# A change to a kernel

A Trainium2 kernel in raw Bass. Each change is traced through the code before it is run; then its result is given, and at the end why.

## The inputs

From the reference program:

~~~python
kernel_name = 'mk_flamingo_gated_d1_seqx_r4_f09ae3'
~~~

The reference program's inputs, by name, type and shape:

~~~text
x: float32 [8, 256, 256]
ctx_1024: float32 [8, 77, 256]
mask_BxS2_bf0: bool [8, 77]
g_xattn: float32 [1]
g_ffn: float32 [1]
L0_xattn_Wq: float32 [256, 256]
L0_xattn_bq: float32 [256]
L0_xattn_Wk: float32 [256, 256]
L0_xattn_bk: float32 [256]
L0_xattn_Wv: float32 [256, 256]
L0_xattn_bv: float32 [256]
L0_xattn_Wo: float32 [256, 256]
L0_xattn_bo: float32 [256]
L0_ffn_gate_w: float32 [8, 256]
L0_ffn_W1: float32 [8, 256, 1024]
L0_ffn_b1: float32 [8, 1024]
L0_ffn_W2: float32 [8, 1024, 256]
L0_ffn_b2: float32 [8, 256]
L0_ffn_sW1: float32 [256, 1024]
L0_ffn_sb1: float32 [1024]
L0_ffn_sW2: float32 [1024, 256]
L0_ffn_sb2: float32 [256]
~~~

## The kernel

This version passes the check below. Parts that the changes do not touch are left out, as marked.

~~~python
from contextlib import ExitStack
import concourse.bass as bass
from concourse import mybir
F32 = mybir.dt.float32
F32R = mybir.dt.float32r
BF16 = mybir.dt.bfloat16
I32 = mybir.dt.int32
U8 = mybir.dt.uint8
ALU = mybir.AluOpType
ACT = mybir.ActivationFunctionType
AX_X = mybir.AxisListType.X
P = 128
EPS = 1e-5
MASKED = -4e30
FAR = 99.0
def each(engine, first, end, body):
    if end - first == 1:
        body(first)
    elif end > first:
        with engine.Fori(first, end) as i:
            body(i)
# ... lines 22 to 32 left out
):
    B, SQ, D = x.shape
    SK = ctx.shape[1]
    H = 16
    DH = D // H
    E, _, F = W1.shape
    NT = B * SQ // P
    TB = SQ // P
    C = D // P
    FC = F // P
    HC = H // C
    CTX = B * SK
    SCALE = float(DH) ** -0.5
    HK = H * SK
    CHUNKS, NPAIR = [], 0
    for j in range(0, HK, P):
        h0, h1 = j // SK, (min(j + P, HK) - 1) // SK + 1
        CHUNKS.append((h0, h1, NPAIR, min(P, HK - j)))
# ... lines 51 to 56 stand in the diff
    NA = NT // 2
    NB = NT - NA
    NR = (TOP * NT * P + E * (P - 1)) // P
    TILES = NA + NR + NB
    R0, R1 = NA, NA + NR
    PH = E + 2
    rows = nc.dram_tensor("routed_x", (NR * P, D), F32, kind="Internal").ap()
    routed_y = nc.dram_tensor("routed_y", (NR * P, D), F32, kind="Internal").ap()
    x_v = x.rearrange("b (j p) d -> p (b j) d", p=P)
    out_v = out.rearrange("b (j p) d -> p (b j) d", p=P)
    ctx_v = ctx.rearrange("b k d -> (b k) d")
    rows_v = rows.rearrange("(t p) d -> t p d", p=P)
    y_v = routed_y.rearrange("(t p) d -> t p d", p=P)
    chunked = lambda w: w.rearrange("(c p) n -> p c n", p=P)
    W1_v = W1.rearrange("e (c p) f -> e p c f", p=P)
    W2_v = W2.rearrange("e (c p) h -> e p c h", p=P)
    with ExitStack() as stack:
        def sb(name, shape, dt=F32, where=stack):
            return where.enter_context(nc.sbuf_tensor(name, shape, dt))
        def sem(name):
            return stack.enter_context(nc.semaphore(name))
        xres = sb("xres", [P, NT, D])
# ... lines 79 to 86 left out
        ident = sb("ident", [P, P])
        ones = sb("ones", [P, P], BF16)
        before = sb("before", [P, P], BF16)
# ... lines 90 to 92 left out
        zeros = sb("zeros", [P, D])
        zeros_bf = sb("zeros_bf", [1, H * (DH + 1)], BF16)
        ones_bf = sb("ones_bf", [1, P], BF16)
        eps = sb("eps", [P, 1])
# ... lines 97 to 99 left out
        tgate = sb("tgate", [P, 2])
        logits = sb("logits", [P, NT, E])
        slot = sb("slot", [P, TOP, NT], I32)
        share = sb("share", [P, TOP, NT])
        phase_of = sb("phase_of", [1, TILES], I32)
        first_tile = sb("first_tile", [1, PH], I32)
        first_half = sb("first_half", [1, PH], I32)
# ... lines 107 to 112 left out
        wq, wo = (a(n, [P, C, D]) for n in ("wq", "wo"))
        bqT, bkT = a("bqT", [P, C]), a("bkT", [P, C])
        bv_bc, bo_bc = a("bv_bc", [P, D]), a("bo_bc", [P, D])
        gate_r = a("gate_r", [E, D])
        gateT = a("gateT", [P, C, E])
        headmask = a("headmask", [P, HC])
        mask_u8 = a("mask_u8", [1, CTX], U8)
        mask_bf = a("mask_bf", [1, CTX], BF16)
        NCT = (CTX + P - 1) // P
        front = a("front", [P, NCT * D])
        ctx_r = front[:].rearrange("p (t d) -> p t d", d=D)
        kTh = a("kTh", [P, C, CTX], F32R)
        kTl = a("kTl", [P, C, CTX], F32R)
# ... lines 126 to 132 left out
        early = spread_v[:].rearrange("p b n d -> p (b n d)")
        ctxT = early[:, 0:C * CTX].rearrange("p (c n) -> p c n", c=C)
        wk, wv = (early[:, C * CTX + n * C * D:C * CTX + (n + 1) * C * D].rearrange("p (c n) -> p c n", c=C)
                  for n in range(2))
        stats = a("stats", [P, NT, 6])
        mv = a("mv", [P, NT, 2])
        lnv = a("lnv", [P, NT])
        rstd = a("rstd", [P, NT])
        nw = a("nw", [P, 3, NT])
# ... lines 142 to 161 left out
        yrow = sb("yrow", [P, D])
# ... lines 163 to 165 left out
        tile_i = sb("tile_i", [1, TILES, PH - 1], I32)
        tile_f = sb("tile_f", [1, TILES, PH - 1])
# ... lines 168 to 177 left out
        ebase = sb("ebase", [P, E])
        starts = sb("starts", [1, PH])
        started = sb("started", [1, TILES, PH - 1])
        phase_f = sb("phase_f", [1, TILES])
        onplace = sb("onplace", [P, TOP, NT, E])
        posf = sb("posf", [P, TOP, NT])
        lead = sb("lead", [P, 2, NT])
        half = sb("half", [P, 2, NT])
        ps = stack.enter_context(nc.psum_tensor("ps", [P, 8, 512], F32))
        HG = (6, 6, 4)
        p_s12 = ps[:, 0:2, 0:HG[0] * SK].rearrange("p n (h k) -> p n h k", k=SK)
        p_s3 = ps[:, 2, 0:HG[2] * SK].rearrange("p (h k) -> p h k", k=SK)
        H12 = HG[0] + HG[1]
        score_parts = ((0, 0, 6, 0, 0), (0, 6, 8, 1, 0), (1, 0, 4, 1, 2 * SK), (1, 4, 8, 2, 0))
        part_bank = (3, 4, 3)
        spread_bank = (6, 7, 3, 4, 6, 7, 6, 6)
        p_in = ps[:, 5, 0:D]
# ... lines 195 to 213 stand in the diff
        S = {n: sem(n) for n in names}
        xrow_in = [sem(f"xrow_in{n}") for n in range(2)]
        g_in = [sem(f"g_in{j}") for j in range(NB)]
        block = stack.enter_context(nc.Block())
        def met(engine):
            engine.wait_ge(S["zero_set"], 1)
        @block.sync
        def _(sp):
            sp.dma_start(ctx_r[:, 0:NCT - 1, :],
# ... lines 223 to 238 stand in the diff
            def load_rows(i, parity, kind):
                if not isinstance(i, int) or i >= 2:
                    sp.wait_ge(S["xT_ps"], i - 1)
                if kind == "routed":
                    src = rows_v[bass.ds(i - R0, 1)].rearrange("o p d -> (o p) d")
                else:
                    src = x2[:, bass.ds(i if kind == "early" else i - NR, 1), :].rearrange("p o d -> p (o d)")
                sp.dma_start(xrow[:, parity, :], src).then_inc(xrow_in[parity], 16)
            each(sp, 0, NA, keep_x2)
# ... lines 248 to 253 stand in the diff
            in_pairs(sp, R0, R1, lambda i, parity: load_rows(i, parity, "routed"))
            sp.wait_ge(S["x2_out"], 16 * NT)
            in_pairs(sp, R1, TILES, lambda i, parity: load_rows(i, parity, "late"))
            def store_out(j):
                sp.wait_ge(S["out_ready"], TOP * j + TOP)
                sp.dma_start(out_v[:, bass.ds(2 * j, 2), :], xres[:, bass.ds(2 * j, 2), :]).then_inc(S["out_stored"], 16)
            each(sp, 0, NB - 1, store_out)
            sp.wait_ge(S["y_done"], NT)
            store_out(NB - 1)
            sp.wait_ge(S["out_stored"], 16 * NB)
            sp.wait_ge(S["rows_zeroed"], 16)
        @block.gpsimd
        def _(pool):
            def load_w1(p, src):
                pool.dma_start(stage1[:], src).then_inc(S["stage1_in"], 16)
            def load_w2(p, src):
                pool.dma_start(stage2[:], src).then_inc(S["stage2_in"], 16)
            sW1_v, sW2_v = chunked(sW1), chunked(sW2)
            pool.memset(ident[:], 0.0).then_inc(S["consts"], 1)
            pool.memset(ones[:], 1.0).then_inc(S["consts"], 1)
            pool.memset(before[:], 1.0).then_inc(S["consts"], 1)
            pool.memset(headmask[:], 1.0).then_inc(S["consts"], 1)
            pool.memset(pairmask[:], 1.0).then_inc(S["consts"], 1)
            pool.memset(earlier[:], 1.0).then_inc(S["consts"], 1)
            pool.iota(iota_i[:], pattern=[[1, E]], base=0, channel_multiplier=0).then_inc(S["consts"], 1)
            pool.wait_ge(S["consts"], 7)
            pool.affine_select(out=ident[:], in_=ident[:], compare_op=ALU.not_equal, fill=1.0, base=0,
                               pattern=[[-1, P]], channel_multiplier=1).then_inc(S["consts"], 1)
            pool.affine_select(out=before[:], in_=before[:], compare_op=ALU.is_gt, fill=0.0, base=0,
                               pattern=[[1, P]], channel_multiplier=-1).then_inc(S["consts"], 1)
            pool.affine_select(out=headmask[:], in_=headmask[:], compare_op=ALU.is_ge, fill=0.0, base=0,
                               pattern=[[-DH, HC]], channel_multiplier=1).then_inc(S["consts"], 1)
            for j, (h0, h1, pair, _) in enumerate(CHUNKS):
                m = pairmask[:, pair:pair + h1 - h0]
                ge = pool.affine_select(out=m, in_=m, compare_op=ALU.is_ge, fill=0.0, base=j * P - h0 * SK,
                                        pattern=[[-SK, h1 - h0]], channel_multiplier=1)
            ge.then_inc(S["consts"], 1)
            pool.affine_select(out=earlier[:], in_=earlier[:], compare_op=ALU.is_gt, fill=0.0, base=0,
                               pattern=[[1, E], [-1, E]], channel_multiplier=0).then_inc(S["consts"], 1)
            pool.wait_ge(S["consts"], 12)
            pool.affine_select(out=headmask[:], in_=headmask[:], compare_op=ALU.is_ge, fill=0.0, base=DH - 1,
                               pattern=[[DH, HC]], channel_multiplier=-1).then_inc(S["consts"], 1)
            for j, (h0, h1, pair, _) in enumerate(CHUNKS):
                m = pairmask[:, pair:pair + h1 - h0]
# ... lines 298 to 309 stand in the diff
                    for whole, part in ((kTh, kdh), (kTl, kdl)):
                        pool.tensor_tensor(
                            part[:, b % 2, c, :, :],
                            whole[:, c, b * SK:(b + 1) * SK].bitcast(F32).unsqueeze(1).to_broadcast([P, HC, SK]),
                            headmask[:].unsqueeze(2).to_broadcast([P, HC, SK]), ALU.mult
                        ).then_inc(S["kd_ready"], 1)
            def load_hi1(s, src):
                pool.dma_start(w1h[:, bass.ds(s, 1), :, :].rearrange("p o c f -> p (o c) f"), src
# ... lines 318 to 321 left out
            def split_w1(p, s):
# ... lines 323 to 326 left out
                pool.tensor_tensor(lo, stage1[:], hi.bitcast(F32), ALU.subtract).then_inc(S["split_w1"], 1)
                met(pool)
                pool.wait_ge(S["split_w1"], p + 1)
            def split_w2(p, s):
# ... lines 331 to 333 left out
                pool.tensor_tensor(both[:, :, D:2 * D], stage2[:], both[:, :, 0:D].bitcast(F32),
                                   ALU.subtract).then_inc(S["split_w2"], 1)
                met(pool)
                pool.wait_ge(S["split_w2"], p + 1)
            def load_b1(s, src):
                pool.dma_start(b1bc[:, bass.ds(s, 1), :].rearrange("p o f -> p (o f)"), src).then_inc(S["b1_in"], 16)
            def load_b2(s, src):
                pool.dma_start(b2bc[:, bass.ds(s, 1), :].rearrange("p o f -> p (o f)"), src).then_inc(S["b2_in"], 16)
# ... lines 342 to 353 left out
            pool.wait_ge(S["zero_set"], 1)
# ... lines 355 to 374 left out
            ready_1(1)
            key_diag(4)
            split_w2(1, 1)
            load_w2(2, expert_w2(1))
            ready_2(1)
# ... lines 380 to 386 stand in the diff
            for t in range(NT):
                for k in range(TOP):
                    pool.indirect_dma_start(
                        out=rows, out_offset=bass.IndirectOffsetOnAxis(ap=slot[:, k, t:t + 1], axis=0),
                        in_=x2[:, t, :], in_offset=None).then_inc(S["scattered"], 16)
            def phase(p, s, bias, here, ahead):
                first = pool.value_load(first_tile[0:1, bass.ds(p - 1, 1)], min_val=R0, max_val=R1)
                halves = pool.value_load(first_half[0:1, bass.ds(p - 1, 1)], min_val=2 * R0, max_val=2 * R1)
# ... lines 395 to 410 left out
            pool.wait_ge(S["tables_set"], 1)
# ... lines 412 to 415 left out
            pool.wait_ge(S["y_stored"], 16 * NR)
            for t in range(NT):
                for k in range(TOP):
# ... lines 419 to 421 left out
                    ).then_inc(g_in[t // 2], 16)
        @block.tensor
        def _(pe):
            mm = nc.tensor.matmul
            pe.wait_ge(S["consts"], 8)
            pe.wait_ge(S["ctx_in"], 32)
            for k in range(NCT):
                n = min(P, CTX - k * P)
                dst = ps[:, k, :]
                for c in range(C):
                    last = nc.tensor.transpose(dst[:, c * P:c * P + n], ctx_r[0:n, k, c * P:(c + 1) * P],
                                               ident[0:n, 0:n])
                last.then_inc(S["ctxT_ps"], 1)
# ... lines 435 to 461 stand in the diff
                    last = nc.tensor.transpose(p_x[:, c, :], xrow[:, parity, c * P:(c + 1) * P], ident[:])
                last.then_inc(S["xT_ps"], 1)
            def turn_hidden(i):
                for n in range(2):
                    pe.wait_ge(S["h_act"], 2 * i + n + 1)
                    for c in range(FC // 2):
                        last = nc.tensor.transpose(p_hT[:, n, c, :], hid[:, n, c * P:(c + 1) * P], ident[:])
                    last.then_inc(S["hT_ps"], 1)
            def up(i, p, s):
                pe.wait_ge(S["w1_ready"], p + 1)
                pe.wait_ge(S["xT_lo"], i + 1)
                for n in range(2):
                    if not isinstance(i, int) or i >= 1:
                        pe.wait_ge(S["h_add"], 2 * i - 1 + n)
                    part = lambda w, c: w[:, bass.ds(s, 1), c, n * (F // 2):(n + 1) * (F // 2)].rearrange(
# ... lines 477 to 482 left out
            def down(i, p, s):
# ... lines 484 to 487 left out
                for c in range(FC):
                    part = lambda n: w2hl[:, bass.ds(s, 1), c, 0:n].rearrange("p o f -> p (o f)")
# ... lines 490 to 504 left out
            def scores(t):
# ... lines 506 to 510 left out
                for c, h0, h1, n, col in score_parts:
                    dst = ps[:, n, col:col + (h1 - h0) * SK]
# ... lines 513 to 578 left out
            def step(t):
# ... lines 580 to 619 left out
                    queries(t + 2)
                if ok(t - 1):
                    project(t - 1)
                if known and t == NT:
# ... lines 624 to 642 stand in the diff
            each(pe, 3, NT - 2, step)
            for t in range(NT - 2, NT + 3):
                step(t)
            def places():
                pe.wait_ge(S["chosen_set"], 1)
                mm(p_place, before[:], chosen[:], start=True, stop=False)
                for u in range(NT):
                    last = mm(p_place[:, u + 1:NT + 1, :], ones[:],
                              chosen[:, u:u + 1, :].to_broadcast([P, NT - u, E]), start=False, stop=u == NT - 1)
                last.then_inc(S["rank_ps"], 1)
# ... lines 653 to 659 left out
            def tile(i, parity, now=None, last=None, between=None):
                known = isinstance(i, int)
                turn_hidden(i - 1)
                if not known or i < TILES:
                    up(i, *(now or phase_at(i)))
                if between:
                    between()
                if not known or i < TILES - 1:
                    turn_rows(i + 1, 1 - parity)
                down(i - 1, *(last or phase_at(i - 1)))
# ... lines 670 to 672 left out
            in_pairs(pe, 2, R0, lambda i, parity: tile(i, parity, (0, 0), (0, 0)))
            pe.wait_ge(S["tables_set"], 2)
            tile(R0, R0 % 2)
            in_pairs(pe, R0 + 1, TILES - 1, tile)
            tile(TILES - 1, (TILES - 1) % 2)
            tile(TILES, TILES % 2)
        @block.scalar
# ... lines 680 to 712 stand in the diff
            def queries(t):
                act.wait_ge(S["q_ps"], t + 1)
                if not isinstance(t, int) or t >= 1:
                    act.wait_ge(S["s_ps"], t)
                for c in range(C):
                    last = act.activation(qTh[:, c, :], p_in[:, c * P:(c + 1) * P], ACT.Identity, bias=bqT[:, c:c + 1])
                last.then_inc(S["q_hi"], 1)
            def exponent(t):
                act.wait_ge(S["p_sub"], t + 1)
                act.activation(front[:, 0:H * SK], front[:, 0:H * SK], ACT.Exp, scale=SCALE).then_inc(S["p_exp"], 1)
            def turned_probs(t, g):
# ... lines 724 to 727 left out
                act.activation(probT[:, j0:j1, :], ps[:, part_bank[g], 0:(j1 - j0) * P].rearrange(
                    "p (j q) -> p j q", q=P), ACT.Copy).then_inc(S["pt_sb"], 1)
            def turned_heads(t):
                act.wait_ge(S["oT_ps"], t + 1)
                act.activation(oT[:].rearrange("p c q -> p (c q)"), p_wo, ACT.Copy).then_inc(S["oT_sb"], 1)
            def rows_hi(i):
                act.wait_ge(S["xT_ps"], i + 1)
                act.activation(xTh[:], p_x, ACT.Copy).then_inc(S["xT_hi"], 1)
            def turned_x2(t):
# ... lines 737 to 739 left out
                act.activation(x2T[:].rearrange("p c q -> p (c q)"), p_in, ACT.Copy).then_inc(S["x2T_sb"], 1)
            def deviation(t):
                act.wait_ge(S["mv2_done"], t + 1)
                act.activation(lnv2[:], mv2[:, 1:2], ACT.Ln, bias=eps[:, 0:1]).then_inc(S["ln2_log"], 1)
# ... lines 744 to 746 left out
                act.activation(r2[:], lnv2[:], ACT.Exp, scale=-0.5).then_inc(S["r2_done"], 1)
# ... lines 748 to 754 left out
                act.activation(nw2[:, 3:4], nw2[:, 2:3], ACT.Copy, scale=r2[:, 0:1]).then_inc(S["nw_d"], 1)
            def step(t):
# ... lines 757 to 768 left out
                if ok(t + 2):
                    norm_in(t + 2)
                    queries(t + 2)
                if ok(t + 1):
# ... lines 773 to 781 stand in the diff
            step(1)
            each(act, 2, NT - 2, step)
            for t in range(NT - 2, NT + 2):
                step(t)
            def hidden_hi(i):
                for n in range(2):
                    act.wait_ge(S["hT_ps"], 2 * i + n + 1)
                    act.activation(hTh[:, n * (FC // 2):(n + 1) * (FC // 2), :], p_hT[:, n, :, :],
                                   ACT.Copy).then_inc(S["hT_hi"], 1)
# ... lines 791 to 794 left out
            def store_y(i):
                act.wait_ge(S["y_sum"], i + 1)
                act.dma_start(y_v[bass.ds(i - R0, 1)].rearrange("o p d -> (o p) d"), yrow[:]).then_inc(S["y_stored"], 16)
            def tile(i, store=False):
                known = isinstance(i, int)
                if not known or i >= 1:
                    hidden_hi(i - 1)
                if store:
                    store_y(i - 2)
                if not known or i < TILES:
                    gelu(i)
                if not known or i < TILES - 1:
                    rows_hi(i + 1)
            tile(0)
            tile(1)
            act.wait_ge(S["share_in"], 1)
            act.activation(lead[:, 1, :], lead[:, 0, :], ACT.Tanh, scale=0.5).then_inc(S["share_tanh"], 1)
# ... lines 812 to 817 left out
        def _(dve):
            tt, ts, stt = dve.tensor_tensor, dve.tensor_scalar, dve.scalar_tensor_tensor
            dve.memset(zeros[:], 0.0).then_inc(S["zero_set"], 1)
            dve.memset(eps[:], EPS)
            dve.memset(neg_eps[:], -0.5 * EPS)
            dve.memset(one_half[:], 1.5)
            dve.memset(vals[:], 1.0).then_inc(S["mask_set"], 1)
            dve.memset(ones_bf[:], 1.0)
            dve.memset(zeros_bf[:], 0.0)
            dve.wait_ge(S["consts"], 8)
# ... lines 828 to 869 stand in the diff
                return ap[:, bass.ds(t, 1), :].rearrange("p o d -> p (o d)")
            def norm_in(t):
                if not isinstance(t, int) or t >= 1:
                    dve.wait_ge(S["xnT_ps"], t)
                ts(xn[:], row(xres, t), row(mv, t)[:, 0:1], col(rstd, t), ALU.subtract, ALU.mult
# ... lines 875 to 881 left out
            def score_max(t):
                dve.wait_ge(S["s_ps"], t + 1)
                dve.tensor_reduce(smax[:, 0:H12].rearrange("p (n h) -> p n h", n=2), p_s12, AX_X, ALU.max)
                dve.tensor_reduce(smax[:, H12:H], p_s3, AX_X, ALU.max).then_inc(S["s_max"], 1)
            def score_sub(t):
# ... lines 887 to 892 left out
                tt(prob[:, H12:H, :], p_s3, smax[:, H12:H].unsqueeze(2).to_broadcast([P, HG[2], SK]),
                   ALU.subtract).then_inc(S["p_sub"], 1)
            def normalise(t):
# ... lines 896 to 900 left out
                tt(o_n[:].rearrange("p (h d) -> p h d", d=DH), p_o[:, :, 0:DH],
                   rsum[:].unsqueeze(2).to_broadcast([P, H, DH]), ALU.mult).then_inc(S["o_norm"], 1)
            def spread_out(q):
# ... lines 904 to 908 left out
                src = ps[:, spread_bank[q], 0:2 * wide * (DH + 1)].rearrange("p (b n d) -> p b n d", b=2, d=DH + 1)
# ... lines 910 to 915 left out
            def residual(t):
                dve.wait_ge(S["wo_ps"], t + 1)
                stt(row(xres, t), p_wo, tgate[:, 0:1], row(xres, t), ALU.mult, ALU.add).then_inc(S["x1_mid"], 1)
                dve.wait_ge(S["x1_mid"], t + 1)
                stt(row(xres, t), bo_bc[:], tgate[:, 0:1], row(xres, t), ALU.mult, ALU.add).then_inc(S["x1_done"], 1)
                met(dve)
                dve.wait_ge(S["x1_done"], t + 1)
                dve.bn_stats(st2[:], row(xres, t)).then_inc(S["st2_done"], 1)
                met(dve)
                dve.wait_ge(S["st2_done"], t + 1)
                dve.bn_aggr(mv2[:], st2[:]).then_inc(S["mv2_done"], 1)
            def rows_lo(i):
                dve.wait_ge(S["xT_hi"], i + 1)
                tt(xTl[:], p_x, xTh[:].bitcast(F32), ALU.subtract).then_inc(S["xT_lo"], 1)
            def hidden_lo(i):
                for n in range(2):
                    dve.wait_ge(S["hT_hi"], 2 * i + n + 1)
                    part = slice(n * (FC // 2), (n + 1) * (FC // 2))
                    tt(hTl[:, part, :], p_hT[:, n, :, :], hTh[:, part, :].bitcast(F32), ALU.subtract
                       ).then_inc(S["hT_lo"], 1)
            def add_b1(i, s):
                for n in range(2):
                    dve.wait_ge(S["h_ps"], 2 * i + n + 1)
                    tt(hid[:, n, :], p_h[:, n, :],
                       b1bc[:, bass.ds(s, 1), n * (F // 2):(n + 1) * (F // 2)].rearrange("p o f -> p (o f)"),
                       ALU.add).then_inc(S["h_add"], 1)
            def norm_two(t):
# ... lines 943 to 946 left out
                ts(x2row[:], row(xres, t), mv2[:, 0:1], nw2[:, 3:4], ALU.subtract, ALU.mult).then_inc(S["x2_ready"], 1)
# ... lines 948 to 950 left out
            def step(t):
# ... lines 952 to 962 left out
                if ok(t + 1):
                    score_max(t + 1)
# ... lines 965 to 967 left out
                    queries_lo(t + 2)
                if ok(t - 1):
                    residual(t - 1)
                if ok(t + 3):
# ... lines 972 to 984 stand in the diff
            for t in range(3):
                step(t)
# ... lines 987 to 993 stand in the diff
                dve.wait_ge(S["route"], n_route[0])
            bc = lambda ap: ap.unsqueeze(2).to_broadcast([P, NT, E])
            far = iota_far[:].unsqueeze(1).to_broadcast([P, NT, E])
# ... lines 997 to 1003 stand in the diff
                then(tt(rt[:], lg[:], bc(top[:, k, :]), ALU.is_equal))
                then(tt(rt[:], rt[:], far, ALU.mult))
                then(dve.tensor_reduce(pick[:, k, :], rt[:], AX_X, ALU.min))
# ... lines 1007 to 1012 stand in the diff
                dve.wait_ge(S["y_ps"], i + 1)
                tt(ysum[:], p_y[:, 0:D], row(b2bc, s), ALU.add).then_inc(S["y_mid"], 1)
                dve.wait_ge(S["y_mid"], i + 1)
                if kind == "routed":
                    if not isinstance(i, int) or i > R0:
                        dve.wait_ge(S["y_stored"], 16 * (i - R0))
                tt(yrow[:], p_y[:, D:2 * D], ysum[:], ALU.add).then_inc(S["y_sum"], 1)
                if kind != "routed":
                    t = i if kind == "early" else i - NR
                    dve.wait_ge(S["y_sum"], i + 1)
                    if isinstance(t, int) and t == NT - 1:
                        dve.wait_ge(S["out_ready"], NT)
                    stt(row(xres, t), yrow[:], tgate[:, 1:2], row(xres, t), ALU.mult, ALU.add
                        ).then_inc(S["y_done"], 1)
            def phase_at(i):
                if isinstance(i, int) and i < R0:
                    return 0
# ... lines 1030 to 1061 stand in the diff
                then(ts(cnt_i[:, 1, :], cnt_i[:, 0, :], 7, None, ALU.logical_shift_right))
                then(ts(etiles[:], cnt_i[:, 1, :], 1.0, None, ALU.max))
                then(tt(etri[:], earlier[:], etiles[:].unsqueeze(1).to_broadcast([P, E, E]), ALU.mult))
                then(dve.tensor_reduce(ebase[:], etri[:], AX_X, ALU.add))
                then(stt(place[:], ebase[:].unsqueeze(1).to_broadcast([P, NT, E]), float(P), p_place[:, 0:NT, :],
                         ALU.mult, ALU.add))
# ... lines 1068 to 1095 stand in the diff
def kernel(**inputs):
    import numpy as np
    import concourse.bacc as bacc
    from concourse import mybir as mb
    from concourse.bass_utils import run_bass_kernel_spmd
# ... lines 1101 to 1111 left out
~~~

## The check

Each version is built for the chip and then run in the instruction-level simulator with its race detector on. The run must end, and the outputs must be finite and agree with the reference within bounds. A version can fail by a data race, a semaphore race, a deadlock, NaN or inf, wrong values, a read of memory that it has not written, or a refusal by the build. The simulator fills memory that was never written with NaN and refuses most reads of bytes that still belong to an earlier tile.

## Change 1, to the kernel above

~~~diff
--- before.py
+++ after.py
@@ -51,6 +51,7 @@
         NPAIR += h1 - h0
     NCH = len(CHUNKS)
     PARTS = ((0, 4), (4, 8), (8, NCH))
+    FIRST = 4
     SPREAD = ((0, NCH // 2), (NCH // 2, NCH))
     assert (P, TB, C, HC * DH) == (128, 2, 2, P) and MASKED * SCALE == -1e30
     TOP = 2
@@ -195,19 +196,19 @@
         p_l = ps[:, 5, 0:E]
         p_wo = ps[:, 6, 0:D]
         p_o = ps[:, 7, 0:H * (DH + 1)].rearrange("p (h d) -> p h d", d=DH + 1)
-        k_banks, v_banks = (0, 1, 2, 5), (3, 4, 6, 7)
+        k_banks, v_banks = (0, 1, 2, 7), (3, 4, 6, 7)
         p_h = ps[:, 0:2, :]
         p_hT = ps[:, 2:4, :].rearrange("p n (c q) -> p n c q", q=P)
         p_y = ps[:, 4, :]
         p_x = ps[:, 5, 0:D].rearrange("p (c q) -> p c q", q=P)
         p_place = ps[:, 7, 0:(NT + 1) * E].rearrange("p (t e) -> p t e", e=E)
-        names = """consts copies_set x_in0 x_in1 ctx_in wk_in wv_in wq_in wo_in small_in zero_set rows_zeroed gate_tanh
+        names = """consts copies_set x_in0 x_in1 ctx_in wk_in wv_in wq_in wo_in bk_in bq_in mask_in gate_w_in bv_in bo_in zero_set rows_zeroed gate_tanh
             ctxT_ps ctxT_sb kT_ps kT_sb kT_lo gates_in v_ps v_sb mask_set gT_ps gT_sb
             ln_stats ln_mv ln_log ln_rstd ln_newton far_set
             kd_ready xn_ready xnT_ps xnT_sb q_ps q_hi q_sb s_ps s_max p_sub p_exp pt_ps pt_sb pv_part v_spread_ps v_spread
             o_sum o_norm oT_ps oT_sb wo_ps x1_mid x1_done st2_done mv2_done ln2_log r2_done
             nw_a nw_b nw_c nw_d x2_ready x2_out x2T_ps x2T_sb l_ps l_sb
-            route chosen_set rank_ps share_in share_tanh tables_set slots_set scattered
+            route tiles_set chosen_set rank_ps share_in share_tanh tables_set slots_set scattered
             stage1_in stage2_in b1_in b2_in w1h_in w2h_in split_w1 split_w2 w1_ready w2_ready
             xT_ps xT_hi xT_lo h_ps h_add h_act hT_ps hT_hi hT_lo y_ps y_mid y_sum y_done y_stored
             g_mid out_ready out_stored""".split()
@@ -223,16 +224,12 @@
                          ctx_v[0:(NCT - 1) * P, :].rearrange("(t p) d -> p t d", p=P)).then_inc(S["ctx_in"], 16)
             sp.dma_start(ctx_r[0:CTX - (NCT - 1) * P, NCT - 1, :],
                          ctx_v[(NCT - 1) * P:CTX, :]).then_inc(S["ctx_in"], 16)
-            for dst, src, key in ((wk, Wk, "wk_in"), (wv, Wv, "wv_in")):
+            sp.dma_start(wk[:], chunked(Wk)).then_inc(S["wk_in"], 16)
+            sp.dma_start(xres[:, 0:FIRST, :], x_v[:, 0:FIRST, :]).then_inc(S["x_in0"], 16)
+            for dst, src, key in ((wv, Wv, "wv_in"), (wq, Wq, "wq_in")):
                 sp.dma_start(dst[:], chunked(src)).then_inc(S[key], 16)
-            sp.dma_start(xres[:, 0:4, :], x_v[:, 0:4, :]).then_inc(S["x_in0"], 16)
-            sp.dma_start(xres[:, 4:NT, :], x_v[:, 4:NT, :]).then_inc(S["x_in1"], 16)
-            for dst, src, key in ((wq, Wq, "wq_in"), (wo, Wo, "wo_in")):
-                sp.dma_start(dst[:], chunked(src)).then_inc(S[key], 16)
-            sp.wait_ge(S["x_in1"], 16)
-            sp.wait_ge(S["zero_set"], 1)
-            sp.dma_start(rows_v.rearrange("t p d -> p t d"),
-                         zeros[:].unsqueeze(1).to_broadcast([P, NR, D])).then_inc(S["rows_zeroed"], 16)
+            sp.dma_start(xres[:, FIRST:NT, :], x_v[:, FIRST:NT, :]).then_inc(S["x_in1"], 16)
+            sp.dma_start(wo[:], chunked(Wo)).then_inc(S["wo_in"], 16)
             def keep_x2(t):
                 sp.wait_ge(S["x2_ready"], t + 1)
                 sp.dma_start(x2[:, bass.ds(t, 1), :].rearrange("p o d -> p (o d)"), x2row[:]).then_inc(S["x2_out"], 16)
@@ -248,6 +245,9 @@
             sp.wait_ge(S["x2_out"], 16 * NA)
             load_rows(0, 0, "early")
             load_rows(1, 1, "early")
+            sp.wait_ge(S["zero_set"], 1)
+            sp.dma_start(rows_v.rearrange("t p d -> p t d"),
+                         zeros[:].unsqueeze(1).to_broadcast([P, NR, D])).then_inc(S["rows_zeroed"], 16)
             each(sp, NA, NT, keep_x2)
             in_pairs(sp, 2, R0, lambda i, parity: load_rows(i, parity, "early"))
             sp.wait_ge(S["scattered"], 16 * TOP * NT)
@@ -298,12 +298,15 @@
                 le = pool.affine_select(out=m, in_=m, compare_op=ALU.is_ge, fill=0.0, base=(h0 + 1) * SK - 1 - j * P,
                                         pattern=[[SK, h1 - h0]], channel_multiplier=-1)
             le.then_inc(S["consts"], 1)
+            pool.dma_start(bv_bc[:], bv.partition_broadcast(P)).then_inc(S["bv_in"], 16)
+            pool.dma_start(gate_r[:], gate_w).then_inc(S["gate_w_in"], 16)
+            pool.dma_start(bo_bc[:], bo.partition_broadcast(P)).then_inc(S["bo_in"], 16)
             pool.wait_ge(S["consts"], 14)
             pool.wait_ge(S["x_in1"], 16)
             load_w1(0, sW1_v)
             load_w2(0, sW2_v)
-            pool.wait_ge(S["kT_lo"], 2 * C)
             def key_diag(b):
+                pool.wait_ge(S["kT_lo"], C if (b + 1) * SK <= CTX // 2 else 2 * C)
                 if b >= 2:
                     pool.wait_ge(S["s_ps"], TB * (b - 1))
                 for c in range(C):
@@ -380,7 +383,7 @@
             for b in range(5, B):
                 key_diag(b)
             pool.wait_ge(S["l_sb"], NT)
-            pool.iota(tile_i[:], pattern=[[1, TILES], [0, PH - 1]], base=0, channel_multiplier=0).then_inc(S["route"], 1)
+            pool.iota(tile_i[:], pattern=[[1, TILES], [0, PH - 1]], base=0, channel_multiplier=0).then_inc(S["tiles_set"], 1)
             pool.wait_ge(S["slots_set"], 1)
             pool.wait_ge(S["rows_zeroed"], 16)
             pool.wait_ge(S["x2_out"], 16 * NT)
@@ -435,27 +438,25 @@
             pe.wait_ge(S["wk_in"], 16)
             pe.wait_ge(S["ctxT_sb"], NCT)
             HALF = CTX // 2
-            for co in range(C):
-                for n in range(2):
+            for n in range(2):
+                for co in range(C):
                     for ci in range(C):
-                        last = mm(ps[:, k_banks[2 * co + n], 0:HALF], wk[:, ci, co * P:(co + 1) * P],
+                        last = mm(ps[:, k_banks[C * n + co], 0:HALF], wk[:, ci, co * P:(co + 1) * P],
                                   ctxT[:, ci, n * HALF:(n + 1) * HALF], start=ci == 0, stop=ci == C - 1)
                     last.then_inc(S["kT_ps"], 1)
-            pe.wait_ge(S["wv_in"], 16)
-            for b in range(B):
-                dst = ps[0:SK, v_banks[b // 2], :]
-                for ci in range(C):
-                    last = mm(dst[:, (b % 2) * D:(b % 2 + 1) * D], ctxT[:, ci, b * SK:(b + 1) * SK], wv[:, ci, :],
-                              start=ci == 0, stop=ci == C - 1)
-                if b % 2:
-                    last.then_inc(S["v_ps"], 1)
-            pe.wait_ge(S["small_in"], 16 * 6)
-            pe.wait_ge(S["v_sb"], B // 2)
-            for c in range(C):
-                last = nc.tensor.transpose(ps[:, 7, c * E:(c + 1) * E], gate_r[:, c * P:(c + 1) * P],
-                                           ident[0:E, 0:E])
-            last.then_inc(S["gT_ps"], 1)
-            pe.wait_ge(S["gT_sb"], 1)
+            def values(batches):
+                for b in batches:
+                    dst = ps[0:SK, v_banks[b // 2], :]
+                    for ci in range(C):
+                        last = mm(dst[:, (b % 2) * D:(b % 2 + 1) * D], ctxT[:, ci, b * SK:(b + 1) * SK], wv[:, ci, :],
+                                  start=ci == 0, stop=ci == C - 1)
+                    if b % 2:
+                        last.then_inc(S["v_ps"], 1)
+            def turn_gate():
+                for c in range(C):
+                    last = nc.tensor.transpose(ps[:, 7, c * E:(c + 1) * E], gate_r[:, c * P:(c + 1) * P],
+                                               ident[0:E, 0:E])
+                last.then_inc(S["gT_ps"], 1)
             def turn_rows(i, parity):
                 pe.wait_ge(xrow_in[parity], 8 * (i - parity) + 16)
                 for c in range(C):
@@ -624,19 +625,26 @@
                     up(0, 0, 0)
                 if ok(t):
                     attend(t, 2)
-            pe.wait_ge(S["kT_lo"], 2 * C)
+            pe.wait_ge(S["wv_in"], 16)
+            values((0, 1))
             norm_in(0)
             pe.wait_ge(S["wq_in"], 16)
-            pe.wait_ge(S["wo_in"], 16)
             queries(0)
+            pe.wait_ge(S["kT_lo"], 2 * C)
+            values(range(2, B))
             pe.wait_ge(S["q_sb"], 1)
             norm_in(1)
             pe.wait_ge(S["mask_set"], 2)
             scores(0)
             queries(1)
+            pe.wait_ge(S["gate_w_in"], 16)
+            pe.wait_ge(S["v_sb"], B // 2)
+            turn_gate()
+            pe.wait_ge(S["gT_sb"], 1)
             pe.wait_ge(S["copies_set"], 1)
             for q in range(4):
                 spread(q)
+            pe.wait_ge(S["wo_in"], 16)
             step(0)
             step(1)
             step(2)
@@ -680,33 +688,24 @@
         def _(act):
             act.dma_start(gates[:, 0:1], g_xattn.partition_broadcast(P)).then_inc(S["gates_in"], 16)
             act.dma_start(gates[:, 1:2], g_ffn.partition_broadcast(P)).then_inc(S["gates_in"], 16)
-            for dst, src in ((bkT, bk), (bqT, bq)):
-                act.dma_start(dst[:], src.rearrange("(c p) -> p c", p=P), allow_slow_non_contiguous=True
-                              ).then_inc(S["small_in"], 16)
-            act.dma_start(mask_u8[:], mask.rearrange("b k -> (b k)").unsqueeze(0)).then_inc(S["small_in"], 16)
-            act.dma_start(gate_r[:], gate_w).then_inc(S["small_in"], 16)
-            act.dma_start(bv_bc[:], bv.partition_broadcast(P)).then_inc(S["small_in"], 16)
-            act.dma_start(bo_bc[:], bo.partition_broadcast(P)).then_inc(S["small_in"], 16)
+            by_chunk = lambda v: v.rearrange("(c p) -> p c", p=P)
+            act.dma_start(bkT[:], by_chunk(bk), allow_slow_non_contiguous=True).then_inc(S["bk_in"], 16)
             act.wait_ge(S["gates_in"], 32)
             act.activation(tgate[:], gates[:], ACT.Tanh).then_inc(S["gate_tanh"], 1)
             act.preload_act_table_set("natural_log_exp_and_others")
-            for k in range(NCT):
-                n = min(P, CTX - k * P)
-                src = ps[:, k, :]
-                act.wait_ge(S["ctxT_ps"], k + 1)
-                act.activation(ctxT[:, :, k * P:k * P + n],
-                               src[:, 0:C * P].rearrange("p (c q) -> p c q", q=P)[:, :, 0:n],
-                               ACT.Copy).then_inc(S["ctxT_sb"], 1)
-            act.wait_ge(S["small_in"], 16 * 6)
-            for co in range(C):
-                for n in range(2):
-                    act.wait_ge(S["kT_ps"], 2 * co + n + 1)
-                    act.activation(kTh[:, co, n * CTX // 2:(n + 1) * CTX // 2], ps[:, k_banks[2 * co + n], 0:CTX // 2],
-                                   ACT.Identity, bias=bkT[:, co:co + 1]).then_inc(S["kT_sb"], 1)
-            act.wait_ge(S["ln_mv"], NT)
-            act.activation(lnv[:], mv[:, :, 1], ACT.Ln, bias=eps[:, 0:1]).then_inc(S["ln_log"], 1)
-            act.wait_ge(S["ln_log"], 1)
-            act.activation(rstd[:], lnv[:], ACT.Exp, scale=-0.5).then_inc(S["ln_rstd"], 1)
+            act.dma_start(mask_u8[:], mask.rearrange("b k -> (b k)").unsqueeze(0)).then_inc(S["mask_in"], 16)
+            act.dma_start(bqT[:], by_chunk(bq), allow_slow_non_contiguous=True).then_inc(S["bq_in"], 16)
+            act.wait_ge(S["bk_in"], 16)
+            def keys_hi(m):
+                act.wait_ge(S["kT_ps"], m + 1)
+                n, co = m // C, m % C
+                act.activation(kTh[:, co, n * CTX // 2:(n + 1) * CTX // 2], ps[:, k_banks[m], 0:CTX // 2],
+                               ACT.Identity, bias=bkT[:, co:co + 1]).then_inc(S["kT_sb"], 1)
+            def deviations(part, t0, t1):
+                act.wait_ge(S["ln_mv"], t1)
+                act.activation(lnv[:, t0:t1], mv[:, t0:t1, 1], ACT.Ln, bias=eps[:, 0:1]).then_inc(S["ln_log"], 1)
+                act.wait_ge(S["ln_log"], part + 1)
+                act.activation(rstd[:, t0:t1], lnv[:, t0:t1], ACT.Exp, scale=-0.5).then_inc(S["ln_rstd"], 1)
             def norm_in(t):
                 act.wait_ge(S["xnT_ps"], t + 1)
                 act.activation(xnT[:].rearrange("p c q -> p (c q)"), p_in, ACT.Copy).then_inc(S["xnT_sb"], 1)
@@ -773,9 +772,16 @@
                     exponent(t + 1)
                 if ok(t - 1):
                     deviation(t - 1)
+            for m in range(C):
+                keys_hi(m)
+            deviations(0, 0, FIRST)
+            for m in range(C, 2 * C):
+                keys_hi(m)
             norm_in(0)
+            act.wait_ge(S["bq_in"], 16)
             queries(0)
             norm_in(1)
+            deviations(1, FIRST, NT)
             queries(1)
             exponent(0)
             step(0)
@@ -828,42 +834,44 @@
             ts(iota_far[:], iota_i[:], -FAR, None, ALU.add).then_inc(S["far_set"], 1)
             dve.tensor_copy(copies[:], ident[0:SK, 0:SK].unsqueeze(1).to_broadcast([SK, 3, SK])
                             ).then_inc(S["copies_set"], 1)
-            dve.wait_ge(S["small_in"], 16 * 6)
-            ts(mask_bf[:], mask_u8[:], MASKED, None, ALU.mult).then_inc(S["mask_set"], 1)
-            for t in range(NT):
-                if t == 0:
-                    dve.wait_ge(S["x_in0"], 16)
-                if t == 4:
-                    dve.wait_ge(S["x_in1"], 16)
-                dve.bn_stats(stats[:, t, :], xres[:, t, :]).then_inc(S["ln_stats"], 1)
-            for t in range(NT):
-                dve.wait_ge(S["ln_stats"], t + 1)
-                dve.bn_aggr(mv[:, t, :], stats[:, t, :]).then_inc(S["ln_mv"], 1)
-            for n in range(2 * C):
-                dve.wait_ge(S["kT_sb"], n + 1)
-                part = slice(n % 2 * CTX // 2, (n % 2 + 1) * CTX // 2)
-                stt(kTl[:, n // 2, part], ps[:, k_banks[n], 0:CTX // 2], bkT[:, n // 2:n // 2 + 1],
-                    kTh[:, n // 2, part].bitcast(F32), ALU.add, ALU.subtract).then_inc(S["kT_lo"], 1)
-            dve.wait_ge(S["mask_set"], 1)
-            for n in range(B // 2):
+            for k in range(NCT):
+                n = min(P, CTX - k * P)
+                dve.wait_ge(S["ctxT_ps"], k + 1)
+                dve.tensor_copy(ctxT[:, :, k * P:k * P + n],
+                                ps[:, k, 0:C * P].rearrange("p (c q) -> p c q", q=P)[:, :, 0:n]
+                                ).then_inc(S["ctxT_sb"], 1)
+            def statistics(t0, t1):
+                for t in range(t0, t1):
+                    dve.bn_stats(stats[:, t, :], xres[:, t, :]).then_inc(S["ln_stats"], 1)
+            def moments(t0, t1):
+                for t in range(t0, t1):
+                    dve.wait_ge(S["ln_stats"], t + 1)
+                    dve.bn_aggr(mv[:, t, :], stats[:, t, :]).then_inc(S["ln_mv"], 1)
+            def keys_lo(m):
+                dve.wait_ge(S["kT_sb"], m + 1)
+                n, co = m // C, m % C
+                part = slice(n * CTX // 2, (n + 1) * CTX // 2)
+                stt(kTl[:, co, part], ps[:, k_banks[m], 0:CTX // 2], bkT[:, co:co + 1],
+                    kTh[:, co, part].bitcast(F32), ALU.add, ALU.subtract).then_inc(S["kT_lo"], 1)
+            def values(n):
                 src = ps[0:SK, v_banks[n], :]
                 dve.wait_ge(S["v_ps"], n + 1)
                 tt(vals[:, 2 * n:2 * n + 2, :, 0:DH],
                    src.rearrange("k (b h d) -> k b h d", b=2, d=DH),
                    bv_bc[0:SK, :].rearrange("k (h d) -> k h d", d=DH).unsqueeze(1).to_broadcast([SK, 2, H, DH]),
                    ALU.add).then_inc(S["v_sb"], 1)
-            dve.wait_ge(S["gT_ps"], 1)
-            dve.tensor_copy(gateT[:], ps[:, 7, 0:C * E].rearrange("p (c e) -> p c e", e=E)).then_inc(S["gT_sb"], 1)
-            dve.wait_ge(S["ln_rstd"], 1)
-            tt(nw[:, 0, :], rstd[:], rstd[:], ALU.mult).then_inc(S["ln_newton"], 1)
-            dve.wait_ge(S["ln_newton"], 1)
-            stt(nw[:, 1, :], mv[:, :, 1], EPS, nw[:, 0, :], ALU.add, ALU.mult).then_inc(S["ln_newton"], 1)
-            dve.wait_ge(S["ln_newton"], 2)
-            ts(nw[:, 2, :], nw[:, 1, :], -0.5, 1.5, ALU.mult, ALU.add).then_inc(S["ln_newton"], 1)
-            dve.wait_ge(S["ln_newton"], 3)
-            tt(rstd[:], rstd[:], nw[:, 2, :], ALU.mult).then_inc(S["ln_newton"], 1)
-            dve.wait_ge(S["ln_newton"], 4)
-            dve.wait_ge(S["gate_tanh"], 1)
+            def newton(part, t0, t1):
+                dve.wait_ge(S["ln_rstd"], part + 1)
+                n = 4 * part
+                tt(nw[:, 0, t0:t1], rstd[:, t0:t1], rstd[:, t0:t1], ALU.mult).then_inc(S["ln_newton"], 1)
+                dve.wait_ge(S["ln_newton"], n + 1)
+                stt(nw[:, 1, t0:t1], mv[:, t0:t1, 1], EPS, nw[:, 0, t0:t1], ALU.add, ALU.mult
+                    ).then_inc(S["ln_newton"], 1)
+                dve.wait_ge(S["ln_newton"], n + 2)
+                ts(nw[:, 2, t0:t1], nw[:, 1, t0:t1], -0.5, 1.5, ALU.mult, ALU.add).then_inc(S["ln_newton"], 1)
+                dve.wait_ge(S["ln_newton"], n + 3)
+                tt(rstd[:, t0:t1], rstd[:, t0:t1], nw[:, 2, t0:t1], ALU.mult).then_inc(S["ln_newton"], 1)
+                dve.wait_ge(S["ln_newton"], n + 4)
             def col(ap, t):
                 return ap[:, bass.ds(t, 1)]
             def row(ap, t):
@@ -972,13 +980,38 @@
                     norm_in(t + 3)
                 if ok(t):
                     normalise(t)
+            dve.wait_ge(S["x_in0"], 16)
+            statistics(0, FIRST)
+            moments(0, FIRST)
+            for m in range(C):
+                keys_lo(m)
+            newton(0, 0, FIRST)
             norm_in(0)
+            for m in range(C, 2 * C):
+                keys_lo(m)
+            dve.wait_ge(S["mask_in"], 16)
+            ts(mask_bf[:], mask_u8[:], MASKED, None, ALU.mult).then_inc(S["mask_set"], 1)
+            dve.wait_ge(S["bv_in"], 16)
+            dve.wait_ge(S["mask_set"], 1)
+            values(0)
             queries_lo(0)
             norm_in(1)
+            values(1)
+            dve.wait_ge(S["x_in1"], 16)
+            statistics(FIRST, NT // 2)
+            values(2)
+            statistics(NT // 2, NT)
+            moments(FIRST, NT)
+            values(3)
+            score_max(0)
             queries_lo(1)
-            score_max(0)
+            dve.wait_ge(S["gT_ps"], 1)
+            dve.tensor_copy(gateT[:], ps[:, 7, 0:C * E].rearrange("p (c e) -> p c e", e=E)).then_inc(S["gT_sb"], 1)
             score_sub(0)
             norm_in(2)
+            newton(1, FIRST, NT)
+            dve.wait_ge(S["gate_tanh"], 1)
+            dve.wait_ge(S["bo_in"], 16)
             dve.wait_ge(S["consts"], 14)
             for q in range(4):
                 spread_out(q)
@@ -987,7 +1020,7 @@
             each(dve, 3, NT - 3, step)
             for t in range(NT - 3, NT + 3):
                 step(t)
-            n_route = [1]
+            n_route = [0]
             def then(instruction):
                 n_route[0] += 1
                 instruction.then_inc(S["route"], 1)
@@ -997,7 +1030,6 @@
             dve.memset(chosen[:], 0.0)
             dve.wait_ge(S["l_sb"], NT)
             dve.wait_ge(S["far_set"], 1)
-            dve.wait_ge(S["route"], 1)
             for k in range(TOP):
                 lg = (logits, lg2)[k]
                 then(dve.tensor_reduce(top[:, k, :], lg[:], AX_X, ALU.max))
@@ -1007,6 +1039,7 @@
                 then(tt(hot[:, k, :, :], far, bc(pick[:, k, :]), ALU.is_equal))
                 if k == 0:
                     then(stt(lg2[:], hot[:, 0, :, :], -1e30, logits[:], ALU.mult, ALU.add))
+                    rows_lo(1)
             tt(chosen[:, 0:NT, :], hot[:, 0, :, :], hot[:, 1, :, :], ALU.add).then_inc(S["chosen_set"], 1)
             tt(lead[:, 0, :], top[:, 0, :], top[:, 1, :], ALU.subtract).then_inc(S["share_in"], 1)
             def result(i, s, kind):
@@ -1030,32 +1063,29 @@
                 if isinstance(i, int) and i >= R1:
                     return (PH - 1) % 2
                 return dve.value_load(phase_of[0:1, bass.ds(i, 1)], min_val=0, max_val=PH - 1) % 2
-            def combine(j, n):
-                t = 2 * j + n
-                if n == 0:
-                    dve.wait_ge(g_in[j], 16 * 2 * TOP)
-                    dve.wait_ge(S["y_done"], NA + j)
+            def combine(t):
+                dve.wait_ge(g_in[t // 2], 16 * 2 * TOP)
+                dve.wait_ge(S["y_done"], min(t + 1, NT - 1))
                 for k in range(TOP):
                     if k == 1:
                         dve.wait_ge(S["g_mid"], t + 1)
                     stt(xres[:, t, :], gath[:, t, k, :], share[:, k, t:t + 1], xres[:, t, :], ALU.mult, ALU.add
                         ).then_inc(S["g_mid"] if k == 0 else S["out_ready"], 1)
-            def tile(i, kind, now=None, last=None, j=None, between=None):
+            COMBINED = ((), (0, 1), (2, 3), (4, 5, 6), (7, 8, 9), (10, 11), (12, 13), (14, 15))
+            def tile(i, kind, now=None, last=None, combined=(), between=None):
                 known = isinstance(i, int)
                 hidden_lo(i - 1)
                 if not known or i < TILES:
                     add_b1(i, phase_at(i) if now is None else now)
+                for t in combined[1:]:
+                    combine(t - 1)
                 if not known or i < TILES - 1:
                     rows_lo(i + 1)
                 if between:
                     between()
-                if j is not None:
-                    combine(j, 0)
-                if j == NB - 1:
-                    combine(j, 1)
+                for t in combined[-1:]:
+                    combine(t)
                 result(i - 1, phase_at(i - 1) if last is None else last, kind)
-                if j is not None and j < NB - 1:
-                    combine(j, 1)
             def slots():
                 dve.wait_ge(S["rank_ps"], 1)
                 then(ts(cnt_i[:, 0, :], p_place[:, NT, :], float(P - 1), None, ALU.add))
@@ -1068,28 +1098,33 @@
                 then(tt(onplace[:], hot[:], place[:].unsqueeze(1).to_broadcast([P, TOP, NT, E]), ALU.mult))
                 then(dve.tensor_reduce(posf[:], onplace[:], AX_X, ALU.add))
                 dve.tensor_copy(slot[:], posf[:]).then_inc(S["slots_set"], 1)
-            rows_lo(1)
+            def tables():
+                dve.wait_ge(S["tiles_set"], 1)
+                then(dve.tensor_copy(tile_f[:], tile_i[:]))
+                then(dve.memset(starts[:], 0.0))
+                then(ts(starts[0:1, 1:1 + E], ebase[0:1, :], float(R0), None, ALU.add))
+                then(dve.memset(starts[0:1, 1 + E:PH], float(R1)))
+                then(ts(first_half[:], starts[:], 2.0, None, ALU.mult))
+                dve.tensor_copy(first_tile[:], starts[:]).then_inc(S["tables_set"], 1)
+                then(tt(started[:], tile_f[:], starts[0:1, 1:PH].unsqueeze(1).to_broadcast([1, TILES, PH - 1]),
+                        ALU.is_ge))
+                then(dve.tensor_reduce(phase_f[:], started[:], AX_X, ALU.add))
+                dve.tensor_copy(phase_of[:], phase_f[:]).then_inc(S["tables_set"], 1)
+            def shares():
+                dve.wait_ge(S["share_tanh"], 1)
+                for k, sign in ((0, 0.5), (1, -0.5)):
+                    then(ts(half[:, k, :], lead[:, 1, :], sign, 0.5, ALU.mult, ALU.add))
+                    then(ts(share[:, k, :], half[:, k, :], tgate[:, 1:2], None, ALU.mult))
             tile(1, "early", 0, 0, between=slots)
-            then(dve.tensor_copy(tile_f[:], tile_i[:]))
-            then(dve.memset(starts[:], 0.0))
-            then(ts(starts[0:1, 1:1 + E], ebase[0:1, :], float(R0), None, ALU.add))
-            then(dve.memset(starts[0:1, 1 + E:PH], float(R1)))
-            then(ts(first_half[:], starts[:], 2.0, None, ALU.mult))
-            dve.tensor_copy(first_tile[:], starts[:]).then_inc(S["tables_set"], 1)
-            then(tt(started[:], tile_f[:], starts[0:1, 1:PH].unsqueeze(1).to_broadcast([1, TILES, PH - 1]), ALU.is_ge))
-            then(dve.tensor_reduce(phase_f[:], started[:], AX_X, ALU.add))
-            dve.tensor_copy(phase_of[:], phase_f[:]).then_inc(S["tables_set"], 1)
-            dve.wait_ge(S["share_tanh"], 1)
-            for k, sign in ((0, 0.5), (1, -0.5)):
-                then(ts(half[:, k, :], lead[:, 1, :], sign, 0.5, ALU.mult, ALU.add))
-                then(ts(share[:, k, :], half[:, k, :], tgate[:, 1:2], None, ALU.mult))
+            tile(2, "early", 0, 0, between=tables)
+            tile(3, "early", 0, 0, between=shares)
             dve.wait_ge(S["tables_set"], 2)
-            each(dve, 2, R0, lambda i: tile(i, "early", 0, 0))
+            each(dve, 4, R0, lambda i: tile(i, "early", 0, 0))
             tile(R0, "early")
             tile(R0 + 1, "routed")
             each(dve, R0 + 2, R1 + 1, lambda i: tile(i, "routed"))
             for i in range(R1 + 1, TILES + 1):
-                tile(i, "late", j=i - R1 - 1)
+                tile(i, "late", combined=COMBINED[i - R1 - 1])
 _INS = ['x', 'ctx_1024', 'mask_BxS2_bf0', 'g_xattn', 'g_ffn', 'L0_xattn_Wq', 'L0_xattn_bq', 'L0_xattn_Wk',
         'L0_xattn_bk', 'L0_xattn_Wv', 'L0_xattn_bv', 'L0_xattn_Wo', 'L0_xattn_bo', 'L0_ffn_gate_w', 'L0_ffn_W1',
         'L0_ffn_b1', 'L0_ffn_W2', 'L0_ffn_b2', 'L0_ffn_sW1', 'L0_ffn_sb1', 'L0_ffn_sW2', 'L0_ffn_sb2']
~~~

### Trace

**Step 1. The hunks, in order.**
- `FIRST = 4` is a new constant.
- `k_banks` goes from (0,1,2,5) to (0,1,2,7). `small_in` splits into `bk_in bq_in mask_in gate_w_in bv_in bo_in`, and `tiles_set` is new.
- SP: loads reordered. The zeroing of `rows` moves after `load_rows(1, 1, "early")`, and SP's `x_in1` wait goes.
- Pool: issues the `bv`, `gate_w` and `bo` loads. The `kT_lo` wait moves into `key_diag`, and `tile_i` signals `tiles_set`.
- PE: K is computed half-major. V is split into `values((0,1))` and `values(range(2, B))`. The gate transpose moves later, and so does the `wo_in` wait.
- ACT: context copies removed; `keys_hi` and a two-part `deviations`.
- - DVE: takes the context copies; `keys_lo`, split statistics, two-part Newton, a new prologue order, `n_route = [0]`, `rows_lo(1)` inside the router, `combine(t)` under `COMBINED`, tables and shares inside tiles 2 and 3.

**Step 2. Sizes.** `COMBINED` ends at 15, so NT = 16. TB = 2 gives B = 8, and C = 2. NA = NB = 8, R0 = 8. CTX//2 = 4·SK, so each half holds exactly four batches.

**Step 3. K banks.** Index `C * n + co` gives (n0,co0)→0, (0,1)→1, (1,0)→2, (1,1)→7. `keys_hi(m)` and `keys_lo(m)` use `n, co = m // C, m % C`, the same numbering. Could K overwrite context transposes that are still being read? PE first waits `ctxT_sb` NCT. DVE now makes those increments, each after `ctxT_ps` k+1, and DVE reads bank k while PE fills another bank. That is ordered.

**Step 4. Bank 7 twice.** Batches 6 and 7 go to V bank 7, which also holds K block m=3. `pe.wait_ge(S["kT_lo"], 2 * C)` stands before `values(range(2, B))`, and `keys_lo(3)` is increment 4, issued after ACT's read (`kT_sb` 4). The early pair uses only bank 3, a context bank already released. `p_in` is bank 5, which K no longer occupies, so `norm_in(0)` and `queries(0)` meet no K data there. `scores(0)` takes banks 0–2 after the same `kT_lo` wait.

**Step 5. Gate and spread banks.** `turn_gate` writes bank 7 after `v_sb` 4, so DVE's `values(3)` has finished with it. DVE copies it after `gT_ps`, and PE waits `gT_sb` before `spread` uses bank 7. Banks 6, 3 and 4 were released by the same `v_sb`. `spread_out` overwrites the bytes of `ctxT`, `wk`, `wv`; `values(3)` waited `v_ps` 4, after PE's last V matmul and hence after all K matmuls.

**Step 6. Does the prologue cycle?**
- DVE: context copies, `x_in0`, `ln_mv` 4, `keys_lo(0)`, `keys_lo(1)`, `newton(0)`.
- ACT: `keys_hi(0)`, `keys_hi(1)`, `deviations(0)`; these need PE's K and `ln_mv` 4, both upstream.
- DVE `norm_in(0)` frees PE `norm_in(0)`. DVE `keys_lo(2)`, `keys_lo(3)` need ACT's next two, issued before ACT's `norm_in(0)`.
- PE then does `queries(0)` and gets `kT_lo` 4. DVE `values(0)` needs `v_ps` 1, already given, and `queries_lo(0)` needs ACT's `q_hi` 1.
- PE `norm_in(1)` needs `q_sb` 1 and DVE's `norm_in(1)`. DVE's `values(1)` to `values(3)` were issued earlier by PE.
- ACT `deviations(1)` needs `ln_mv` 16, which DVE gives before `values(3)`. `score_max(0)` needs `scores(0)`, whose printed inputs all precede. `queries_lo(1)` then needs ACT `queries(1)`, with `s_ps` 1 already there.
- PE's gate transpose needs `v_sb` 4, and DVE reaches its copy next.

The printed order closes without a cycle.

**Step 7. Newton split.** Part 0 uses `ln_newton` 1–4, part 1 uses 5–8, and each stage waits for its predecessor. The Vector page warns that same-engine read-after-write needs such a wait. `norm_in(2)` reads column 2, inside 0–3. Column 4 is first needed by step 1's `norm_in(4)`, after `newton(1, FIRST, NT)`. ACT's second `rstd` write covers 4–15, disjoint from columns DVE is reading.

**Step 8. Small loads.** `bkT`: ACT waits `bk_in`; DVE follows through `kT_sb`. `bqT`: ACT waits `bq_in`; DVE follows through `q_hi`. `mask_u8`, `bv_bc` and `bo_bc` have DVE waits before first use, and `gate_r` has a PE wait. Each semaphore has one DMA, so 16 means landed. `wo_in` is waited before `step(0)`, ahead of any `project`.

**Step 9. Pool.** Batch 3 ends at 4·SK, so `C` increments suffice: `keys_lo(0)` and `keys_lo(1)` cover both chunks of half 0. Batch 4 waits for 4. `headmask` is covered by `consts` 14.

**Step 10. Zeroing and scatter.** SP issues it after tile 1's load, with its `zero_set` wait. Pool still waits `rows_zeroed` 16 and `x2_out` 16·NT before scattering. Nothing SP waits for in between depends on the scatter.

**Step 11. `rows_lo(1)` before `chosen_set`.** It waits `xT_hi` 2, from ACT `tile(0)`, from PE `turn_rows(1)`. If PE called `places` first, this would hang, since `places` waits `chosen_set`. The PE calls are left out. The printed `tile` has `if between: between()` after `up(i, ...)`; `up(1)` needs `xT_lo` 2, and no printed PE call uses `between`. That points to `places` inside tile 1, after `turn_rows(1)`, but the left-out lines hold the proof. The overwrite of `xTl` follows `xT_ps` 2, which follows PE's `up(0)`.

**Step 12. Route, tables, shares.** Pool no longer increments `route`, so DVE counts from 0 alone, and `tiles_set` guards `tile_i`. `ebase` is written by `slots` in tile 1 and read in tile 2. DVE's tiles 2 and 3 need nothing that stands behind Pool's and PE's table waits: those are early tiles with phase 0 weights. ACT issues the tanh after its `tile(1)`, before DVE's tile 3 reaches `shares`.

**Step 13. `combine`.** Trip n starts with `y_done` 8+n.
- Trip 1: `combine(0)`, `combine(1)`, needing 1 and 2.
- Trip 4, (7,8,9): `combine(7)`, `combine(8)`, then 9; needs 10, has 12.
- Trip 7: `combine(14)` needs 15, has 15; `combine(15)` needs min(16,15) = 15.

The result for t = 15 then waits `out_ready` 16, which `combine(15)` has just given. Order is 0 to 15, so `g_mid` t+1 fits, and so does SP's `2j+2`. The first `g_in` wait, now ahead of `rows_lo` in tile R1+2, needs the store of routed tile R1−1. ACT issues that in `tile(R1+1)` after `hidden_hi(R1)`, independent of this DVE wait.

**Step 14. Weighing.** No printed line yields a fault. The riskiest new access is V in bank 7 over K block 3, closed by `pe.wait_ge(S["kT_lo"], 2 * C)`. The remaining doubt is a hang at the early `rows_lo(1)`, resting on left-out PE calls. The forecast is a pass.

Verdict before the run: it passes the check (chance of passing: 86 in 100).

### Result

The version failed with a data race.

~~~text
RaceCondition: Single-core race (core 0)
WRITE(yrow) without proper synchronization with prior op READ(yrow) that updates y_stored to 624, but this WRITE only waited on y_stored >= 608. The prior op is SDMA packets on HWDGE queue of Activation (qActDynamicHW) engines 0,1,2,3,4,5,6,7,8,9,10,11,12,13,14,15 (#43 on engine 0).
Prior Instruction I-2499 : ACT DMACopy out=[dt.float32@routed_y_set:R[Activation_tmp_2497][[256, 128], [1, 256]], R64[Activation_bcreg1_lo:Activation_bcreg1_hi]] in=[dt.float32@yrow_set:[[256, 128], [1, 256]], R64[Activation_bcreg1_lo:Activation_bcreg1_hi]] queue=qActDynamicHW mode=Copy oob_is_err=True cce_op=AluOpType.bypass single_packet=False ant_dge_precooked=True  update:S[y_stored]+=16
Current Instruction I-3352 : DVE TensorTensor wait:S[y_mid]>=48 out=[dt.float32@yrow_set:[[256, 128], [1, 256]]] in=[dt.float32@ps_set+2304:[[4096, 128], [1, 256]], dt.float32@ysum_set:[[256, 128], [1, 256]]] op=AluOpType.add  update:S[y_sum]++1
~~~

## Trying a fix

The message puts ACT's read of `yrow`, raising `y_stored` to 624, against a DVE write that has seen 608. With `NR` = 39, 624 is 16 * 39, the last routed store. The write's `y_mid` 48 makes it `result(R1, ...)`, i = 47. The routed branch gave 608 at i = 46; a late result has no such wait. Formerly `combine(0, 0)` preceded it in tile `R1 + 1` and waited `g_in[0]`, which Pool's gathers raise only after `y_stored` 16 * NR. The leading `()` of `COMBINED` removed that cover. A repair can wait for 624 before this write. Placed in `result`, it keeps the new combine schedule. Later late results follow on the same engine and no further store reads `yrow`, so one place suffices.

~~~diff
--- before.py
+++ after.py
@@ -1050,4 +1050,6 @@
                     if not isinstance(i, int) or i > R0:
                         dve.wait_ge(S["y_stored"], 16 * (i - R0))
+                if kind == "late" and i == R1:
+                    dve.wait_ge(S["y_stored"], 16 * NR)
                 tt(yrow[:], p_y[:, D:2 * D], ysum[:], ALU.add).then_inc(S["y_sum"], 1)
                 if kind != "routed":
~~~

The wait counts all 39 stores, so the overwrite follows the last read of `yrow`. It might hang if ACT's last store needed a later DVE step, but it stands after `rows_lo(i + 1)`, where the old kernel already waited for the stronger `g_in[0]`. The `COMBINED` counts of `y_done` and `out_ready` hold on recount. A second fault in the remaining late tiles is possible, though a pass is much likelier. Chance of passing: 90 in 100.

The patched version passed the check.

The run confirms that the added wait closes the race and that no hang follows; the patched version was not run on a chip. It cures the fault: the write waits for the store that still reads `yrow`, and no more. The combine schedule stays, and only an unsafe overlap goes. That no later store reads `yrow` rests partly on ACT's left-out tile calls, though Pool's printed `16 * NR` fits it.

## Why change 1 failed

By the Trainium skill's page "DMA: Bandwidth & Descriptors", a DMA's data counts as landed only at its semaphore's full count; until then a store may still be reading its source. Before the change the gathers' semaphore gave DVE that full count indirectly. On a chip the store could therefore send tile 47's bytes to `routed_y`; that outcome is not run.

The trace in hindsight. Step 13 went wrong. It hand-ran trips 1, 4 and 7 and left out trip 0, where `COMBINED` holds `()`.

It did notice the moved wait: "The first `g_in` wait, now ahead of `rows_lo` in tile R1+2, needs the store of routed tile R1−1." It tested this only for a hang, and did not ask what the old wait in tile R1+1 had been protecting.

The printed code would have shown it: `yrow` is one buffer, `store_y` reads it asynchronously, and the removed `combine(j, 0)` stood before `result(i - 1, ...)`. Running `result(R1)` by hand finds no `y_stored` wait at 16·NR before the write.

The step's counts for trips 1, 4 and 7 hold on recount. Step 14's "No printed line yields a fault" is false as a consequence.

To carry over. When a change moves or empties a call that contains a semaphore wait, list every later read or write that the wait also ordered through its chain, and run the first trip where the call no longer happens. Here that means the reuse of a single buffer still being read by a DMA.
